# A change to a kernel

A Trainium2 kernel in Tile. Each change is traced through the code before it is run; then its result is given, and at the end why.

## The inputs

From the reference program:

~~~python
kernel_name = 'mk_seq_postln_d4_jaxref_r4_6b13e6'
~~~

The reference program's inputs, by name, type and shape:

~~~text
L0_attn_x: float32 [2, 1024, 1024]
L0_attn_Wqk_w: float32 [256, 1024]
L0_attn_Wqk_b: float32 [256]
L0_attn_Wv_w: float32 [128, 1024]
L0_attn_Wv_b: float32 [128]
L0_attn_Wo_w: float32 [1024, 128]
L0_attn_Wo_b: float32 [1024]
L0_ffn_up: float32 [16, 64, 256]
L0_ffn_down: float32 [16, 256, 64]
L0_ffn_perm: int32 [1024]
L1_attn_conv_w: float32 [3, 1024, 768]
L1_attn_conv_b: float32 [768]
L1_attn_wq: float32 [256, 16, 64]
L1_attn_bq: float32 [16, 64]
L1_attn_wk: float32 [256, 16, 64]
L1_attn_bk: float32 [16, 64]
L1_attn_wv: float32 [256, 16, 64]
L1_attn_bv: float32 [16, 64]
L1_attn_wo: float32 [16, 64, 256]
L1_attn_bo: float32 [256]
L1_attn_proj_w: float32 [256, 1024]
L1_attn_proj_b: float32 [1024]
L1_ffn_weight: float32 [1024, 1024]
L1_ffn_bias: float32 [1024]
L1_ffn_gate_w: float32 [8, 1024]
L1_ffn_in_channel_scale: float32 [8, 1024]
L1_ffn_out_channel_scale: float32 [8, 1024]
L2_attn_in_proj_w: float32 [1024, 4096]
L2_attn_conv_w: float32 [2048, 4]
L2_attn_conv_b: float32 [2048]
L2_attn_x_proj_w: float32 [96, 2048]
L2_attn_dt_proj_w: float32 [2048, 64]
L2_attn_dt_bias: float32 [2048]
L2_attn_A_log: float32 [2048, 16]
L2_attn_D_param: float32 [2048]
L2_attn_out_proj_w: float32 [1024, 2048]
L2_attn_dt_ln_w: float32 [64]
L2_attn_B_ln_w: float32 [16]
L2_attn_C_ln_w: float32 [16]
L2_ffn_w_packed: int32 [1024, 512]
L2_ffn_w_scales: float32 [1024, 8]
L2_ffn_perm: int32 [1024]
L2_ffn_bias: float32 [1024]
L3_attn_Wqkv: float32 [1024, 768]
L3_attn_bqkv: float32 [768]
L3_attn_Wo: float32 [256, 1024]
L3_attn_bo: float32 [1024]
L3_ffn_base_W: float32 [1024, 1024]
L3_ffn_base_b: float32 [1024]
L3_ffn_router_W: float32 [15, 1024]
L3_ffn_router_b: float32 [15]
L3_ffn_A: float32 [8, 16, 1024]
L3_ffn_B: float32 [8, 1024, 16]
L3_ffn_expert_map: int32 [15]
~~~

## The kernel

This version passes the check below. Parts that the changes do not touch are left out, as marked.

~~~python
import math
from contextlib import ExitStack
import concourse.bass as bass
import concourse.tile as tile
from concourse import mybir
from concourse.masks import make_identity
F = mybir.dt.float32
I = mybir.dt.int32
R = mybir.dt.float32r
AF = mybir.ActivationFunctionType
ALU = mybir.AluOpType
AX = mybir.AxisListType
PSUM = bass.MemoryType.PSUM
DRAM = bass.MemoryType.DRAM
P = 128
B = 2
S = 1024
D = 1024
NT = S // P
KD = D // P
HALF = 512
WB = 8
class Net:
    def __init__(self, ctx, tc, ins, out):
        self.tc, self.nc, self.i, self.out = tc, tc.nc, ins, out
        nc = self.nc
        self.const = ctx.enter_context(tc.tile_pool(name="const", bufs=1))
        self.wp = ctx.enter_context(tc.tile_pool(name="wp", bufs=WB))
        self.bp = ctx.enter_context(tc.tile_pool(name="bp", bufs=2))
        self.sp = ctx.enter_context(tc.tile_pool(name="sp", bufs=3))
        self.pp = ctx.enter_context(tc.tile_pool(name="pp", bufs=8, space=PSUM))
        self.dp = ctx.enter_context(tc.tile_pool(name="dp", bufs=1, space=DRAM))
# ... lines 33 to 35 left out
        self.x = c.tile([P, NT, D], F, name="x")
        self.xT = c.tile([P, KD, S + 2], F, name="xT")
        nc.gpsimd.memset(self.xT[:, :, 0:1], 0.0)
        nc.gpsimd.memset(self.xT[:, :, S + 1 : S + 2], 0.0)
        self.ident = c.tile([P, P], F, name="ident")
        make_identity(nc, self.ident)
        self.eps5 = c.tile([P, 1], F, name="eps5")
        nc.gpsimd.memset(self.eps5, 1e-5)
        self.eps6 = c.tile([P, 1], F, name="eps6")
        nc.gpsimd.memset(self.eps6, 1e-6)
        self.one = c.tile([P, 1], F, name="one")
        nc.gpsimd.memset(self.one, 1.0)
        self.sel = c.tile([P, 4, 32], F, name="sel")
        nc.sync.dma_start(self.sel, self.i["l2_sel"])
    def nm(self, s):
        self.count += 1
        return f"{s}_{self.count}"
    def ps(self):
        return self.pp.tile([P, HALF], F, tag="ps", name=self.nm("ps"))
    def small(self, shape, tag, dtype=F):
        return self.sp.tile(shape, dtype, tag=tag, name=self.nm(tag))
    def w(self, src=None, rows=P):
        t = self.wp.tile([P, 1024], F, tag="w", name=self.nm("w"))
        if src is not None:
            n = src.shape[-1]
            self.nc.sync.dma_start(t[:rows, :n], src)
        return t
    def param(self, pool, name, shape, dtype=F):
        t = pool.tile(shape, dtype, name=self.nm(name))
        self.nc.sync.dma_start(t, self.i[name])
        return t
    def row(self, name):
        t = self.bp.tile([P, D], F, tag="row", name=self.nm("row"))
        self.nc.sync.dma_start(t, self.i[name].partition_broadcast(P))
        return t
    def evac(self, out, in_):
        self.evacs += 1
        if self.evacs % 2:
            self.nc.vector.tensor_copy(out, in_)
        else:
            self.nc.scalar.copy(out, in_)
    def mm(self, out, pairs):
        n = len(pairs)
        for j, (lhsT, rhs) in enumerate(pairs):
            self.nc.tensor.matmul(out, lhsT, rhs, start=j == 0, stop=j == n - 1)
    def xcols(self, k, t0, n):
        return self.xT[:, k, 1 + t0 : 1 + t0 + n]
    def load_x(self, b):
        for tt in range(NT):
            self.nc.sync.dma_start(self.x[:, tt, :], self.i["x"][b, tt * P : (tt + 1) * P, :])
            self.to_xT(tt)
    def to_xT(self, tt):
        nc = self.nc
        for g in range(2):
            p = self.ps()
            for j in range(4):
                k = 4 * g + j
                nc.tensor.transpose(p[:, j * P : (j + 1) * P], self.x[:, tt, k * P : (k + 1) * P], self.ident)
            self.evac(
                self.xT[:, 4 * g : 4 * g + 4, 1 + tt * P : 1 + (tt + 1) * P],
                p.rearrange("p (k t) -> p k t", k=4),
            )
    def add_row(self, row):
        for tt in range(NT):
            self.nc.gpsimd.tensor_tensor(self.x[:, tt, :], self.x[:, tt, :], row, ALU.add)
    def add_x(self, tt, half, p):
        xs = self.x[:, tt, half * HALF : (half + 1) * HALF]
        self.nc.vector.tensor_tensor(xs, xs, p, ALU.add)
    def ln(self, tt):
        nc = self.nc
        st = self.small([P, 2, 6], "st")
        for h in range(2):
            nc.vector.bn_stats(st[:, h, :], self.x[:, tt, h * HALF : (h + 1) * HALF])
        mv = self.small([P, 2], "mv")
        nc.vector.bn_aggr(mv, st.rearrange("p a b -> p (a b)"))
        sd = self.small([P, 1], "sd")
        nc.scalar.activation(sd, mv[:, 1:2], AF.Sqrt, bias=self.eps5)
        rs = self.small([P, 1], "rs")
        nc.vector.reciprocal(rs, sd)
        nc.vector.tensor_scalar(self.x[:, tt, :], self.x[:, tt, :], mv[:, 0:1], rs, ALU.subtract, ALU.mult)
    def softmax_rows(self, t, shape, tag):
        nc = self.nc
        p, a, n = shape
        m = self.small([p, a], tag + "m")
        nc.vector.tensor_reduce(m, t, AX.X, ALU.max)
        nc.vector.tensor_tensor(t, t, m.unsqueeze(2).to_broadcast(shape), ALU.subtract)
        nc.scalar.activation(t, t, AF.Exp)
        s = self.small([p, a], tag + "s")
        nc.vector.tensor_reduce(s, t, AX.X, ALU.add)
        r = self.small([p, a], tag + "r")
        nc.vector.reciprocal(r, s)
        nc.vector.tensor_tensor(t, t, r.unsqueeze(2).to_broadcast(shape), ALU.mult)
    def l0_attn(self, b):
# ... lines 129 to 131 left out
        row = self.row("l0_bo")
        self.add_row(row)
        with self.tc.tile_pool(name=self.nm("l0a"), bufs=1) as lp, self.tc.tile_pool(name=self.nm("l0pt"), bufs=2) as ptp:
            bias = self.param(lp, "l0_bqkv", [P, 3])
            qT = lp.tile([P, 2, S], F, name=self.nm("qT"))
            kT = lp.tile([P, 2, S], F, name=self.nm("kT"))
            v = lp.tile([P, NT, 8, 32], F, name=self.nm("v"))
            ao = lp.tile([P, NT, P], F, name=self.nm("ao"))
# ... lines 140 to 143 left out
            nmax = [lp.tile([P, P], F, name=self.nm("nmax")) for _ in range(4)]
            for t in nmax:
                nc.gpsimd.memset(t, 0.0)
            for th in range(2):
                ts = slice(th * HALF, (th + 1) * HALF)
                for s, dst in ((0, qT), (1, kT), (2, v)):
# ... lines 150 to 153 left out
                    st = ptp.tile([P, HALF], F, tag="st", bufs=4, name=self.nm("st"))
# ... lines 155 to 166 left out
            for th in range(2):
# ... lines 168 to 191 left out
                for g in range(2):
                    po = self.ps()
                    for kt in range(NT):
# ... lines 195 to 204 left out
                        pt = ptp.tile([P, 4, HALF], F, tag="pt", bufs=3, name=self.nm("pt"))
# ... lines 206 to 215 left out
                    oT = ptp.tile([P, HALF], F, tag="oT", name=self.nm("oT"))
# ... lines 217 to 223 left out
                    on = ptp.tile([P, 16, 16], F, tag="on", name=self.nm("on"))
# ... lines 225 to 236 left out
                for tt in range(4 * th, 4 * th + 4):
                    p = self.ps()
                    nc.tensor.transpose(p[:, :P], ao[:, tt, :], self.ident)
                    aoT = ptp.tile([P, P], F, tag="aoT", name=self.nm("aoT"))
# ... lines 241 to 247 left out
    def l0_ffn(self, b):
# ... lines 249 to 251 left out
        xd = self.dp.tile([D, S], F, name=self.nm("xd"))
        yd = self.dp.tile([D, S], F, name=self.nm("yd"))
        with self.tc.tile_pool(name=self.nm("l0f"), bufs=1) as lp, self.tc.tile_pool(name=self.nm("l0g"), bufs=2) as gp:
# ... lines 255 to 257 left out
            for j in range(KD):
                t = lp.tile([P, S], F, tag="t", bufs=9, name=self.nm("t"))
# ... lines 260 to 262 left out
                o = gp.tile([P, S], F, tag="o", name=self.nm("o"))
                for th in range(2):
                    po = self.ps()
                    gl = gp.tile([P, 2, 2, HALF], F, tag="g", bufs=3, name=self.nm("g"))
# ... lines 267 to 297 left out
            for k in range(KD):
                t = lp.tile([P, S], F, tag="t", bufs=9, name=self.nm("t"))
# ... lines 300 to 311 left out
    def l1_attn(self, b):
        nc, i = self.nc, self.i
        row = self.row("l1_projb")
        self.add_row(row)
        with self.tc.tile_pool(name=self.nm("l1a"), bufs=1) as lp, self.tc.tile_pool(name=self.nm("l1s"), bufs=2) as spool:
# ... lines 317 to 320 left out
            mask = lp.tile([P, P], F, name=self.nm("mask"))
# ... lines 322 to 326 left out
            qkv = lp.tile([P, 6, S], F, name=self.nm("qkv"))
# ... lines 328 to 342 left out
            for th in range(2):
                ts = slice(th * HALF, (th + 1) * HALF)
                qh = lp.tile([P, 8, HALF], F, tag="qh", name=self.nm("qh"))
                kh = lp.tile([P, 8, HALF], F, tag="kh", name=self.nm("kh"))
                vh = lp.tile([P, 4, D], F, tag="vh", name=self.nm("vh"))
# ... lines 348 to 392 left out
                o2 = spool.tile([P, 2, HALF], F, tag="o2", bufs=1, name=self.nm("o2"))
# ... lines 394 to 417 left out
    def l1_softmax(self, p, mask, spool):
        nc = self.nc
        s = spool.tile([P, 4, P], F, tag="s", bufs=4, name=self.nm("s"))
# ... lines 421 to 423 left out
        nm = self.small([P, 4], "l1m")
        nc.vector.tensor_reduce(nm, s, AX.X, ALU.max, negate=True)
# ... lines 426 to 436 left out
        pt = spool.tile([P, HALF], F, tag="pt", bufs=4, name=self.nm("pt"))
        nc.vector.tensor_copy(pt, p)
        return pt
    def l1_ffn(self, b):
        nc, i = self.nc, self.i
        row = self.row("l1_fb")
        self.add_row(row)
        with self.tc.tile_pool(name=self.nm("l1f"), bufs=1) as lp, self.tc.tile_pool(name=self.nm("l1t"), bufs=2) as tp:
# ... lines 445 to 447 left out
            ws = lp.tile([P, KD, D], R, name=self.nm("ws"))
# ... lines 449 to 454 left out
            rt = lp.tile([P, NT, 8], F, name=self.nm("rt"))
            nc.vector.tensor_copy(rt, p[:, :64].rearrange("p (t e) -> p t e", e=8))
            self.softmax_rows(rt, [P, NT, 8], "l1f")
            rT = lp.tile([8, S], F, name=self.nm("rT"))
# ... lines 459 to 463 left out
            for th in range(2):
                hi = lp.tile([P, KD, HALF], R, tag="hi", name=self.nm("hi"))
                lo = lp.tile([P, KD, HALF], R, tag="lo", name=self.nm("lo"))
# ... lines 467 to 475 left out
                for q in range(4):
                    tt = 4 * th + q
                    for nh in range(2):
# ... lines 479 to 481 left out
                        os = tp.tile([P, HALF], F, tag="os", name=self.nm("os"))
                        nc.scalar.copy(os, p)
                        p = self.ps()
                        self.mm(
                            p, [(t[:, k, q * P : (q + 1) * P], ws[:, k, ns]) for k in range(KD) for t in (hi, lo)]
                        )
                        nc.vector.tensor_tensor(os, os, p, ALU.mult)
                        self.add_x(tt, nh, os)
                    self.ln(tt)
                    self.to_xT(tt)
    def l2_attn(self, b):
        nc, i = self.nc, self.i
        NCH, N, NR = 16, 16, 64
        NF = NR + 2 * N
        with (
            self.tc.tile_pool(name=self.nm("l2a"), bufs=1) as lp,
            self.tc.tile_pool(name=self.nm("l2q"), bufs=3) as qp,
            self.tc.tile_pool(name=self.nm("l2t"), bufs=2) as tp,
        ):
            cw = self.param(lp, "l2_convw", [P, NCH, 4])
            cb = self.param(lp, "l2_convb", [P, NCH])
            dtb = self.param(lp, "l2_dtb", [P, NCH])
            dpar = self.param(lp, "l2_D", [P, NCH])
            A = self.param(lp, "l2_Alog", [P, NCH * N])
            nc.scalar.activation(A, A, AF.Exp)
            nc.vector.tensor_scalar(A, A, -1.0, None, ALU.mult)
            lnw = lp.tile([P, NF], F, name=self.nm("lnw"))
            nc.sync.dma_start(lnw, i["l2_lnw"].partition_broadcast(P))
            wx = lp.tile([P, NCH * NF], F, name=self.nm("wx"))
            for j in range(2):
                nc.sync.dma_start(wx[:, j * 8 * NF : (j + 1) * 8 * NF], i["l2_xp"][j])
            wd = [self.w(i["l2_dtw"][j], NR) for j in range(2)]
            hist = lp.tile([P, NCH, 3], F, name=self.nm("hist"))
            nc.gpsimd.memset(hist, 0.0)
            hst = lp.tile([P, NCH * N], F, name=self.nm("hst"))
            def tmp(tag, bufs=2, n=HALF):
                return tp.tile([P, n], F, tag=tag, bufs=bufs, name=self.nm(tag))
            def dram(tag, n=HALF):
                return [self.dp.tile([P, n], F, name=self.nm(tag)) for _ in range(NCH)]
            xcd, szd, ddd, yd = [[dram(t, n) for _ in range(2)] for t, n in
                                 (("xcd", HALF), ("szd", HALF), ("ddd", 2 * HALF), ("yd", HALF))]
            px = {}
            def l2_in(u, c):
                u0 = u * HALF
                w = self.w(i["l2_in"][c])
                p = self.ps()
                self.mm(p, [(w[:, k * P : (k + 1) * P], self.xcols(k, u0, HALF)) for k in range(KD)])
                xp = tmp("xp", n=HALF + 3)
                nc.gpsimd.tensor_copy(xp[:, 0:3], hist[:, c, :])
                nc.scalar.copy(xp[:, 3:], p)
                nc.gpsimd.tensor_copy(hist[:, c, :], xp[:, HALF:])
                w = self.w(i["l2_in"][16 + c])
                p = self.ps()
                self.mm(p, [(w[:, k * P : (k + 1) * P], self.xcols(k, u0, HALF)) for k in range(KD)])
                acc = tmp("xo")
                nc.scalar.activation(acc, xp[:, 0:HALF], AF.Identity, scale=cw[:, c, 0:1], bias=cb[:, c : c + 1])
                for k in range(1, 4):
                    nc.vector.scalar_tensor_tensor(
                        acc, xp[:, k : k + HALF], cw[:, c, k : k + 1], acc, ALU.mult, ALU.add
                    )
                nc.scalar.activation(acc, acc, AF.Silu)
                nc.sync.dma_start(xcd[u][c][:], acc)
                sz = tmp("zo")
                nc.scalar.activation(sz, p, AF.Silu)
                nc.sync.dma_start(szd[u][c][:], sz)
                if c == 0:
                    px[u] = self.ps()
                nc.tensor.matmul(
                    px[u][:NF, :], wx[:, c * NF : (c + 1) * NF], acc, start=c == 0, stop=c == NCH - 1
                )
            def l2_norm(u):
                raw = tmp("xo")
                nc.scalar.copy(raw[:NF, :], px[u][:NF, :])
                p = self.ps()
                for tt in range(4):
                    nc.tensor.transpose(
                        p[:, tt * NF : (tt + 1) * NF], raw[:NF, tt * P : (tt + 1) * P], self.ident[:NF, :NF]
                    )
                pT = self.ps()
                pn = tmp("pn", 1, 4 * NF)
                nc.scalar.activation(pn, p[:, : 4 * NF], AF.Square)
                ss = self.small([P, 4, 3], "ss")
                parts = ((0, NR), (NR, N), (NR + N, N))
                pnv, pv = [t.rearrange("p (t f) -> p t f", f=NF) for t in (pn, p[:, : 4 * NF])]
                for j, (lo, n) in enumerate(parts):
                    nc.vector.tensor_reduce(ss[:, :, j], pnv[:, :, lo : lo + n], AX.X, ALU.add)
                nc.scalar.activation(ss[:, :, 0:1], ss[:, :, 0:1], AF.Sqrt, bias=self.eps6, scale=1.0 / NR)
                nc.scalar.activation(ss[:, :, 1:3], ss[:, :, 1:3], AF.Sqrt, bias=self.eps6, scale=1.0 / N)
                rr = self.small([P, 4, 3], "rr")
                nc.vector.reciprocal(rr, ss)
                for tt in range(4):
                    for j, (lo, n) in enumerate(parts):
                        nc.vector.scalar_tensor_tensor(
                            pnv[:, tt, lo : lo + n], pv[:, tt, lo : lo + n], rr[:, tt, j : j + 1],
                            lnw[:, lo : lo + n], ALU.mult, ALU.mult,
                        )
                    nc.tensor.transpose(pT[:NF, tt * P : (tt + 1) * P], pnv[:, tt, :], self.ident)
                dbc = tp.tile([NF, HALF], F, tag="dbc", bufs=1, name=self.nm("dbc"))
                nc.vector.tensor_copy(dbc, pT[:NF, :])
                bcd = self.dp.tile([2 * N, HALF], F, name=self.nm("bcd"))
                nc.sync.dma_start(bcd[:], dbc[NR:NF, :])
                br, cr = tmp("br", 1), tmp("cr", 1)
                for t, r0 in ((br, 0), (cr, N)):
                    nc.sync.dma_start(t, bcd[r0 : r0 + N, :].unsqueeze(1).to_broadcast([N, 8, HALF]))
                return dbc, br, cr
            def l2_dt(u, c, dbc):
                p = self.ps()
                nc.tensor.matmul(
                    p, wd[c // 8][:NR, (c % 8) * P : (c % 8 + 1) * P], dbc[0:NR, :], start=True, stop=True
                )
                xc = tmp("xi")
                nc.sync.dma_start(xc, xcd[u][c][:])
                e, one, lg = tmp("e", 1), tmp("one", 1), tmp("lg", 1)
                dd = tmp("dd", n=2 * HALF)
                dt, dtx = dd[:, 0:HALF], dd[:, HALF:]
                nc.scalar.activation(e, p, AF.Abs, bias=dtb[:, c : c + 1])
                nc.scalar.activation(e, e, AF.Exp, scale=-1.0)
                nc.vector.tensor_scalar(dt, p, dtb[:, c : c + 1], 0.0, ALU.add, ALU.max)
                nc.scalar.activation(one, e, AF.Identity, bias=self.one)
                nc.scalar.activation(lg, one, AF.Ln)
                nc.vector.scalar_tensor_tensor(e, one, 1.0, e, ALU.subtract, ALU.subtract)
                nc.gpsimd.tensor_tensor(lg, lg, e, ALU.subtract)
                nc.gpsimd.tensor_tensor(dt, dt, lg, ALU.add)
                nc.gpsimd.tensor_tensor(dtx, dt, xc, ALU.mult)
                nc.sync.dma_start(ddd[u][c][:], dd)
            def l2_scan(u, c, br, cr):
                xc, sz = tmp("xs"), tmp("zs")
                nc.sync.dma_start(xc, xcd[u][c][:])
                nc.sync.dma_start(sz, szd[u][c][:])
                py = self.ps()
                rows = ddd[u][c].rearrange("(j q d) t -> q d j t", j=4, q=4)
                for q in range(4):
                    dt = qp.tile([P, 4, HALF], F, tag="dt", bufs=2, name=self.nm("dt"))
                    h = qp.tile([P, 4, HALF], F, tag="h", name=self.nm("h"))
                    for t, t0 in ((dt, 0), (h, HALF)):
                        for j in range(4):
                            nc.sync.dma_start(
                                t[:, j], rows[q][:, j, t0 : t0 + HALF].unsqueeze(0).to_broadcast([N, 8, HALF])
                            )
                    nc.gpsimd.tensor_tensor(h, h, br.unsqueeze(1).to_broadcast([P, 4, HALF]), ALU.mult)
                    g0 = c * 16 + 4 * q
                    for j in range(4):
                        dA = self.ps()
                        nc.scalar.activation(dA, dt[:, j, :], AF.Exp, scale=A[:, g0 + j : g0 + j + 1])
                        nc.vector.tensor_tensor_scan(
                            h[:, j, :], dA, h[:, j, :], hst[:, g0 + j : g0 + j + 1] if u else 0.0, ALU.mult, ALU.add
                        )
                    if u == 0:
                        nc.scalar.copy(hst[:, g0 : g0 + 4], h[:, :, HALF - 1])
                    nc.vector.tensor_tensor(h, h, cr.unsqueeze(1).to_broadcast([P, 4, HALF]), ALU.mult)
                    for j in range(4):
                        r = slice(32 * j, 32 * j + 32)
                        nc.tensor.matmul(py[r, :], self.sel[:, q, :], h[:, j, :], start=q == 0, stop=q == 3)
                nc.vector.scalar_tensor_tensor(xc, xc, dpar[:, c : c + 1], py, ALU.mult, ALU.add)
                nc.vector.tensor_tensor(xc, xc, sz, ALU.mult)
                nc.sync.dma_start(yd[u][c][:], xc)
            def l2_out(u):
                for nh in range(2):
                    acc = [self.ps() for _ in range(4)]
                    for c2 in range(NCH // 2):
                        w = self.w(i["l2_out"][nh, c2])
                        y = self.w()
                        for cc in range(2):
                            nc.sync.dma_start(y[:, cc * HALF : (cc + 1) * HALF], yd[u][2 * c2 + cc][:])
                        for cc in range(2):
                            c = 2 * c2 + cc
                            for tt in range(4):
                                nc.tensor.matmul(
                                    acc[tt],
                                    y[:, cc * HALF + tt * P : cc * HALF + (tt + 1) * P],
                                    w[:, cc * HALF : (cc + 1) * HALF],
                                    start=c == 0,
                                    stop=c == NCH - 1,
                                )
                    for tt in range(4):
                        self.add_x(4 * u + tt, nh, acc[tt])
                for tt in range(4):
                    self.ln(4 * u + tt)
                    self.to_xT(4 * u + tt)
            for c in range(NCH):
                l2_in(0, c)
            nbc = l2_norm(0)
            for u in range(2):
                dbc, br, cr = nbc
                l2_dt(u, 0, dbc)
                for c in range(NCH):
                    if c < NCH - 1:
                        l2_dt(u, c + 1, dbc)
                    l2_scan(u, c, br, cr)
                    if u == 0:
                        l2_in(1, c)
                if u == 0:
                    nbc = l2_norm(1)
                l2_out(u)
    def l2_dequant(self):
        nc, i = self.nc, self.i
        self.wq = self.dp.tile([D, D], F, name="wq")
        with self.tc.tile_pool(name="deq", bufs=1) as lp:
            idx = self.param(lp, "l2_perm", [P, 4, 2], I)
            for c in range(4):
                sc = self.w()
                for g in range(2):
                    nc.sync.dma_start(
                        sc[64 * g : 64 * g + 64, :], i["l2_scales"][2 * c + g].partition_broadcast(64)
                    )
                pk = lp.tile([P, D], I, tag="pk", name=self.nm("pk"))
                nc.sync.dma_start(pk, i["l2_packed"][c * P : (c + 1) * P, :])
                for s in range(2):
                    q = lp.tile([P, D], I, tag="q", name=self.nm("q"))
                    if s == 0:
                        nc.vector.tensor_scalar(q, pk, 15, None, ALU.bitwise_and)
                    else:
                        nc.vector.tensor_scalar(q, pk, 4, 15, ALU.logical_shift_right, ALU.bitwise_and)
                    f = self.w()
                    nc.vector.scalar_tensor_tensor(f, q, 8.0, sc, ALU.subtract, ALU.mult)
                    nc.gpsimd.indirect_dma_start(
                        out=self.wq[:],
                        out_offset=bass.IndirectOffsetOnAxis(ap=idx[:, c, s : s + 1], axis=0),
                        in_=f,
                        in_offset=None,
                    )
    def l2_ffn(self, b):
        row = self.row("l2_fb")
        self.add_row(row)
        wt = [self.w(self.wq[k * P : (k + 1) * P, :]) for k in range(KD)]
        for tt in range(NT):
            for nh in range(2):
                p = self.ps()
                self.mm(p, [(self.xcols(k, tt * P, P), wt[k][:, nh * HALF : (nh + 1) * HALF]) for k in range(KD)])
                self.add_x(tt, nh, p)
            self.ln(tt)
            self.to_xT(tt)
    def l3_attn(self, b):
        nc, i = self.nc, self.i
        row = self.row("l3_bo")
        self.add_row(row)
        wt = [self.w(i["l3_wqkv"][k]) for k in range(KD)]
        with self.tc.tile_pool(name=self.nm("l3a"), bufs=1) as lp, self.tc.tile_pool(name=self.nm("l3p"), bufs=2) as tp:
            bqk = self.param(lp, "l3_bqk", [P, 4])
            bv = lp.tile([P, 256], F, name=self.nm("bv"))
            nc.sync.dma_start(bv, i["l3_bv"].partition_broadcast(P))
            qk = lp.tile([P, 4, S], F, name=self.nm("qk"))
            v = lp.tile([P, NT, 256], F, name=self.nm("v"))
# ... lines 725 to 738 left out
            for th in range(2):
                pt = lp.tile([P, NT, HALF], F, tag="pt", bufs=2, name=self.nm("pt"))
                rinv = lp.tile([P, 4], F, tag="rinv", bufs=2, name=self.nm("rinv"))
                for q in range(4):
# ... lines 743 to 756 left out
                    pr = tp.tile([P, S], F, tag="pr", name=self.nm("pr"))
# ... lines 758 to 772 left out
                oT = tp.tile([P, 2, HALF], F, tag="oT", bufs=1, name=self.nm("oT"))
# ... lines 774 to 789 left out
    def l3_ffn(self, b):
        nc, i = self.nc, self.i
        NR = 15
        row = self.row("l3_fb")
        self.add_row(row)
        with self.tc.tile_pool(name=self.nm("l3f"), bufs=1) as lp:
            rw = self.param(lp, "l3_rw", [P, KD, NR])
            rb = lp.tile([P, NR], F, name=self.nm("rb"))
            nc.sync.dma_start(rb, i["l3_rb"].partition_broadcast(P))
            mp = self.param(lp, "l3_map", [NR, 1], I)
            mf = lp.tile([NR, 1], F, name=self.nm("mf"))
            nc.vector.tensor_copy(mf, mp)
            ei = lp.tile([NR, 8, 16], I, name=self.nm("ei"))
            nc.gpsimd.iota(ei, pattern=[[1, 8], [0, 16]], base=0, channel_multiplier=0)
            oh = lp.tile([NR, P], F, name=self.nm("oh"))
            nc.vector.tensor_copy(oh, ei.rearrange("p a b -> p (a b)"))
            nc.vector.tensor_scalar(oh, oh, mf, None, ALU.is_equal)
            before = lp.tile([P, NR, NR], F, name=self.nm("before"))
# ... lines 808 to 815 left out
            pr = lp.tile([P, NT, NR], F, name=self.nm("pr"))
# ... lines 817 to 826 left out
            gt = lp.tile(sh, F, name=self.nm("gt"))
            eq = lp.tile(sh, F, name=self.nm("eq"))
# ... lines 829 to 833 left out
            rank = lp.tile([P, NT, NR], F, name=self.nm("rank"))
            nc.vector.tensor_reduce(rank, gt, AX.X, ALU.add)
            nc.vector.scalar_tensor_tensor(pr, rank, 7.5, pr, ALU.is_lt, ALU.mult)
            prT = lp.tile([NR, S], F, name=self.nm("prT"))
# ... lines 838 to 843 left out
            hT = lp.tile([P, S], F, name=self.nm("hT"))
# ... lines 845 to 854 left out
            for tt in range(NT):
# ... lines 856 to 865 left out
                nc.sync.dma_start(self.out[b, tt * P : (tt + 1) * P, :], self.x[:, tt, :])
def net_kernel(tc, ins, out):
    with ExitStack() as ctx:
        net = Net(ctx, tc, ins, out)
# ... lines 870 to 879 left out
def layouts(g):
    import numpy as np
    c = np.ascontiguousarray
    def rows(w, per):
        k, n = w.shape
        return c(w.reshape(k // (per * P), per, P, n).transpose(0, 2, 1, 3).reshape(-1, P, per * n))
    def cols(v):
        return c(v.reshape(-1, P).T)
    o = {"x": c(g("L0_attn_x"))}
    w = g("L0_attn_Wqk_w").reshape(P, 2, D)
    bias = g("L0_attn_Wqk_b").reshape(P, 2)
# ... lines 891 to 898 left out
    cw = g("L1_attn_conv_w").reshape(3, KD, P, 6, P)
# ... lines 900 to 911 left out
    o["l1_fb"] = c(g("L1_ffn_bias"))
    o["l1_gate"] = rows(g("L1_ffn_gate_w").T, 8)[0].reshape(P, KD, 8)
    o["l1_ics"] = c(g("L1_ffn_in_channel_scale"))
    o["l1_ocs"] = c(g("L1_ffn_out_channel_scale"))
    w = g("L2_attn_in_proj_w").reshape(KD, P, 32, P)
    o["l2_in"] = c(w.transpose(2, 1, 0, 3).reshape(32, P, 1024))
    o["l2_convw"] = c(g("L2_attn_conv_w").reshape(16, P, 4).transpose(1, 0, 2))
    o["l2_convb"] = cols(g("L2_attn_conv_b"))
    o["l2_xp"] = rows(g("L2_attn_x_proj_w").T, 8)
    o["l2_dtw"] = c(g("L2_attn_dt_proj_w").T.reshape(64, 2, 1024).transpose(1, 0, 2))
    o["l2_dtb"] = cols(g("L2_attn_dt_bias"))
    o["l2_Alog"] = c(g("L2_attn_A_log").reshape(16, 4, 4, 8, 16).transpose(4, 3, 0, 2, 1).reshape(P, 256))
    eye = np.eye(32, dtype=np.float32).reshape(4, 8, 32)
    o["l2_sel"] = c(np.tile(eye.transpose(1, 0, 2), (16, 1, 1)))
    o["l2_D"] = cols(g("L2_attn_D_param"))
    w = g("L2_attn_out_proj_w").T.reshape(8, 2, P, 2, HALF)
    o["l2_out"] = c(w.transpose(3, 0, 2, 1, 4).reshape(2, 8, P, 1024))
    o["l2_lnw"] = np.concatenate([g("L2_attn_dt_ln_w"), g("L2_attn_B_ln_w"), g("L2_attn_C_ln_w")])
    o["l2_packed"] = c(g("L2_ffn_w_packed").T)
    o["l2_scales"] = c(g("L2_ffn_w_scales").T)
    o["l2_perm"] = c(g("L2_ffn_perm").reshape(4, P, 2).transpose(1, 0, 2))
    o["l2_fb"] = c(g("L2_ffn_bias"))
    o["l3_wqkv"] = rows(g("L3_attn_Wqkv"), 1)
    o["l3_bqk"] = cols(g("L3_attn_bqkv")[:512])
    o["l3_bv"] = c(g("L3_attn_bqkv")[512:])
    o["l3_wo"] = rows(g("L3_attn_Wo"), 1)
    o["l3_bo"] = c(g("L3_attn_bo"))
    o["l3_fw"] = rows(g("L3_ffn_base_W").T, 1)
# ... lines 940 to 946 left out
def kernel(**inputs):
# ... lines 948 to 952 left out
    ins = {
        name: nc.dram_tensor(name, a.shape, mybir.dt.from_np(a.dtype), kind="ExternalInput").ap()
        for name, a in arrays.items()
    }
    out = nc.dram_tensor("out", (B, S, D), F, kind="ExternalOutput").ap()
# ... lines 958 to 962 left out
~~~

## The check

Each version is built for the chip and then run in the instruction-level simulator with its race detector on. The run must end, and the outputs must be finite and agree with the reference within bounds. A version can fail by a data race, a semaphore race, a deadlock, NaN or inf, wrong values, a read of memory that it has not written, or a refusal by the build. The simulator fills memory that was never written with NaN and refuses most reads of bytes that still belong to an earlier tile. Tile gives a tile its slot at its first write; tiles of one tag take their slots in the order in which the code first writes them, while other ready work may be reordered; a deadlock over slots is found when the kernel is built.

## Change 1, to the kernel above

~~~diff
--- before.py
+++ after.py
@@ -493,6 +493,7 @@
         nc, i = self.nc, self.i
         NCH, N, NR = 16, 16, 64
         NF = NR + 2 * N
+        SL = 8 * NCH
         with (
             self.tc.tile_pool(name=self.nm("l2a"), bufs=1) as lp,
             self.tc.tile_pool(name=self.nm("l2q"), bufs=3) as qp,
@@ -511,44 +512,57 @@
             for j in range(2):
                 nc.sync.dma_start(wx[:, j * 8 * NF : (j + 1) * 8 * NF], i["l2_xp"][j])
             wd = [self.w(i["l2_dtw"][j], NR) for j in range(2)]
+            w = self.w(i["l2_rep"])
+            rep = lp.tile([P, 8, P], R, name=self.nm("rep"))
+            nc.scalar.copy(rep.rearrange("p g n -> p (g n)"), w)
             hist = lp.tile([P, NCH, 3], F, name=self.nm("hist"))
             nc.gpsimd.memset(hist, 0.0)
             hst = lp.tile([P, NCH * N], F, name=self.nm("hst"))
             def tmp(tag, bufs=2, n=HALF):
                 return tp.tile([P, n], F, tag=tag, bufs=bufs, name=self.nm(tag))
-            def dram(tag, n=HALF):
-                return [self.dp.tile([P, n], F, name=self.nm(tag)) for _ in range(NCH)]
-            xcd, szd, ddd, yd = [[dram(t, n) for _ in range(2)] for t, n in
-                                 (("xcd", HALF), ("szd", HALF), ("ddd", 2 * HALF), ("yd", HALF))]
-            px = {}
-            def l2_in(u, c):
-                u0 = u * HALF
-                w = self.w(i["l2_in"][c])
-                p = self.ps()
-                self.mm(p, [(w[:, k * P : (k + 1) * P], self.xcols(k, u0, HALF)) for k in range(KD)])
+            def dram(tag, shape, dtype=F):
+                return [[self.dp.tile(shape, dtype, name=self.nm(tag)) for _ in range(NCH)] for _ in range(2)]
+            xcd, szd, yd = [dram(t, [P, HALF]) for t in ("xcd", "szd", "yd")]
+            dxd = dram("dxd", [32, 4, HALF])
+            hld = dram("hld", [P, 2, HALF])
+            px, norms, hl, hs, dA, py = {}, {}, {}, {}, {}, {}
+            late = {}
+            def at(k, f, *args):
+                late.setdefault(k, []).append((f, args))
+            def l2_x(u, c, p):
                 xp = tmp("xp", n=HALF + 3)
-                nc.gpsimd.tensor_copy(xp[:, 0:3], hist[:, c, :])
+                nc.scalar.copy(xp[:, 0:3], hist[:, c, :])
                 nc.scalar.copy(xp[:, 3:], p)
-                nc.gpsimd.tensor_copy(hist[:, c, :], xp[:, HALF:])
-                w = self.w(i["l2_in"][16 + c])
-                p = self.ps()
-                self.mm(p, [(w[:, k * P : (k + 1) * P], self.xcols(k, u0, HALF)) for k in range(KD)])
+                nc.scalar.copy(hist[:, c, :], xp[:, HALF:])
+                nc.scalar.activation(p, xp[:, 0:HALF], AF.Identity, scale=cw[:, c, 0:1], bias=cb[:, c : c + 1])
+                return xp
+            def l2_taps(c, p, xp):
+                for k in range(1, 4):
+                    nc.vector.scalar_tensor_tensor(p, xp[:, k : k + HALF], cw[:, c, k : k + 1], p, ALU.mult, ALU.add)
+            def l2_silu(u, c, p, zo):
                 acc = tmp("xo")
-                nc.scalar.activation(acc, xp[:, 0:HALF], AF.Identity, scale=cw[:, c, 0:1], bias=cb[:, c : c + 1])
-                for k in range(1, 4):
-                    nc.vector.scalar_tensor_tensor(
-                        acc, xp[:, k : k + HALF], cw[:, c, k : k + 1], acc, ALU.mult, ALU.add
-                    )
-                nc.scalar.activation(acc, acc, AF.Silu)
+                nc.scalar.activation(acc, p, AF.Silu)
+                nc.scalar.activation(zo, zo, AF.Silu)
                 nc.sync.dma_start(xcd[u][c][:], acc)
-                sz = tmp("zo")
-                nc.scalar.activation(sz, p, AF.Silu)
-                nc.sync.dma_start(szd[u][c][:], sz)
+                nc.sync.dma_start(szd[u][c][:], zo)
+                return acc
+            def l2_px(u, c, acc):
                 if c == 0:
                     px[u] = self.ps()
                 nc.tensor.matmul(
                     px[u][:NF, :], wx[:, c * NF : (c + 1) * NF], acc, start=c == 0, stop=c == NCH - 1
                 )
+            def l2_in(u, c):
+                u0 = u * HALF
+                pz, p = self.ps(), self.ps()
+                for t, m in ((pz, 16), (p, 0)):
+                    w = self.w(i["l2_in"][m + c])
+                    self.mm(t, [(w[:, k * P : (k + 1) * P], self.xcols(k, u0, HALF)) for k in range(KD)])
+                xp = l2_x(u, c, p)
+                zo = tmp("zo")
+                nc.scalar.copy(zo, pz)
+                l2_taps(c, p, xp)
+                l2_px(u, c, l2_silu(u, c, p, zo))
             def l2_norm(u):
                 raw = tmp("xo")
                 nc.scalar.copy(raw[:NF, :], px[u][:NF, :])
@@ -557,7 +571,6 @@
                     nc.tensor.transpose(
                         p[:, tt * NF : (tt + 1) * NF], raw[:NF, tt * P : (tt + 1) * P], self.ident[:NF, :NF]
                     )
-                pT = self.ps()
                 pn = tmp("pn", 1, 4 * NF)
                 nc.scalar.activation(pn, p[:, : 4 * NF], AF.Square)
                 ss = self.small([P, 4, 3], "ss")
@@ -567,6 +580,7 @@
                     nc.vector.tensor_reduce(ss[:, :, j], pnv[:, :, lo : lo + n], AX.X, ALU.add)
                 nc.scalar.activation(ss[:, :, 0:1], ss[:, :, 0:1], AF.Sqrt, bias=self.eps6, scale=1.0 / NR)
                 nc.scalar.activation(ss[:, :, 1:3], ss[:, :, 1:3], AF.Sqrt, bias=self.eps6, scale=1.0 / N)
+                nc.scalar.preload_act_table_set("natural_log_exp_and_others")
                 rr = self.small([P, 4, 3], "rr")
                 nc.vector.reciprocal(rr, ss)
                 for tt in range(4):
@@ -575,67 +589,256 @@
                             pnv[:, tt, lo : lo + n], pv[:, tt, lo : lo + n], rr[:, tt, j : j + 1],
                             lnw[:, lo : lo + n], ALU.mult, ALU.mult,
                         )
+                pT = self.ps()
+                for tt in range(4):
                     nc.tensor.transpose(pT[:NF, tt * P : (tt + 1) * P], pnv[:, tt, :], self.ident)
-                dbc = tp.tile([NF, HALF], F, tag="dbc", bufs=1, name=self.nm("dbc"))
-                nc.vector.tensor_copy(dbc, pT[:NF, :])
+                dbc = tp.tile([NF, HALF], F, tag="dbc", bufs=2, name=self.nm("dbc"))
+                nc.scalar.copy(dbc, pT[:NF, :])
                 bcd = self.dp.tile([2 * N, HALF], F, name=self.nm("bcd"))
                 nc.sync.dma_start(bcd[:], dbc[NR:NF, :])
-                br, cr = tmp("br", 1), tmp("cr", 1)
+                br, cr = tmp("br"), tmp("cr", 1)
                 for t, r0 in ((br, 0), (cr, N)):
                     nc.sync.dma_start(t, bcd[r0 : r0 + N, :].unsqueeze(1).to_broadcast([N, 8, HALF]))
-                return dbc, br, cr
-            def l2_dt(u, c, dbc):
+                norms[u] = [dbc, br, cr, None]
+            def l2_cr(u):
+                norms[u][3] = self.ps()
+                nc.scalar.copy(norms[u][3], norms[u][2])
+            def l2_dt(u, c, k):
                 p = self.ps()
                 nc.tensor.matmul(
-                    p, wd[c // 8][:NR, (c % 8) * P : (c % 8 + 1) * P], dbc[0:NR, :], start=True, stop=True
+                    p, wd[c // 8][:NR, (c % 8) * P : (c % 8 + 1) * P], norms[u][0][0:NR, :], start=True, stop=True
                 )
-                xc = tmp("xi")
+                xc = tmp("xi", 1)
                 nc.sync.dma_start(xc, xcd[u][c][:])
                 e, one, lg = tmp("e", 1), tmp("one", 1), tmp("lg", 1)
-                dd = tmp("dd", n=2 * HALF)
-                dt, dtx = dd[:, 0:HALF], dd[:, HALF:]
-                nc.scalar.activation(e, p, AF.Abs, bias=dtb[:, c : c + 1])
-                nc.scalar.activation(e, e, AF.Exp, scale=-1.0)
-                nc.vector.tensor_scalar(dt, p, dtb[:, c : c + 1], 0.0, ALU.add, ALU.max)
-                nc.scalar.activation(one, e, AF.Identity, bias=self.one)
-                nc.scalar.activation(lg, one, AF.Ln)
-                nc.vector.scalar_tensor_tensor(e, one, 1.0, e, ALU.subtract, ALU.subtract)
-                nc.gpsimd.tensor_tensor(lg, lg, e, ALU.subtract)
-                nc.gpsimd.tensor_tensor(dt, dt, lg, ALU.add)
-                nc.gpsimd.tensor_tensor(dtx, dt, xc, ALU.mult)
-                nc.sync.dma_start(ddd[u][c][:], dd)
-            def l2_scan(u, c, br, cr):
-                xc, sz = tmp("xs"), tmp("zs")
+                dt, dtx = lg, xc
+                hi = tp.tile([P, HALF], R, tag="hi", bufs=1, name=self.nm("hi"))
+                lo = tp.tile([P, HALF], R, tag="lo", bufs=1, name=self.nm("lo"))
+                def act1():
+                    nc.scalar.activation(e, p, AF.Abs, bias=dtb[:, c : c + 1])
+                    nc.scalar.activation(e, e, AF.Exp, scale=-1.0)
+                def act2():
+                    nc.vector.tensor_scalar(p, p, dtb[:, c : c + 1], 0.0, ALU.add, ALU.max)
+                    nc.scalar.activation(one, e, AF.Identity, bias=self.one)
+                    nc.scalar.activation(lg, one, AF.Ln)
+                def pool1():
+                    nc.gpsimd.tensor_scalar(one, one, 1.0, None, ALU.subtract)
+                    nc.gpsimd.tensor_tensor(e, e, one, ALU.subtract)
+                    nc.gpsimd.tensor_tensor(lg, lg, e, ALU.add)
+                def sum1():
+                    nc.vector.tensor_tensor(dt, lg, p, ALU.add)
+                def parts():
+                    nc.scalar.copy(hi, dt)
+                    nc.gpsimd.tensor_tensor(dtx, dt, xc, ALU.mult)
+                    for j in range(4):
+                        nc.sync.dma_start(dxd[u][c][:, j, :], dtx[32 * j : 32 * j + 32, :])
+                def low():
+                    nc.gpsimd.tensor_tensor(lo, dt, hi.bitcast(F), ALU.subtract)
+                    for s, t in ((0, hi), (1, lo)):
+                        nc.sync.dma_start(hld[u][c][:, s, :], t.bitcast(F))
+                def load():
+                    t = qp.tile([P, 2, HALF], F, tag="hl", bufs=2, name=self.nm("hl"))
+                    for s in range(2):
+                        nc.sync.dma_start(
+                            t[64 * s : 64 * s + 64], hld[u][c][:, s, :].rearrange("(a r) t -> r a t", a=2)
+                        )
+                    hl[u, c] = t
+                for n, f in enumerate((act1, act2, pool1, sum1, parts, low)):
+                    at(k + 1 + n, f)
+                at(k + 8, load)
+            def of(k):
+                return k // SL, k % SL // 8, k % 8 // 2, k % 2
+            def rows(k):
+                u, c, q, jj = of(k)
+                h = qp.tile([P, 2, HALF], F, tag="h", bufs=9, name=self.nm("h"))
+                src = dxd[u][c][8 * q : 8 * q + 8, 2 * jj : 2 * jj + 2, :].rearrange("d j t -> d (j t)")
+                nc.sync.dma_start(
+                    h.rearrange("p j t -> p (j t)"), src.unsqueeze(0).to_broadcast([N, 8, 2 * HALF])
+                )
+                hs[k] = h
+            def times_b(k):
+                nc.gpsimd.tensor_tensor(
+                    hs[k], hs[k], norms[of(k)[0]][1].unsqueeze(1).to_broadcast([P, 2, HALF]), ALU.mult
+                )
+            def decay(k, m):
+                u, c, q, jj = of(k)
+                dA[k, m] = self.ps()
+                nc.tensor.matmul(dA[k, m], rep[:, 4 * m + q, :], hl[u, c][:, jj, :].bitcast(R), start=True, stop=True)
+                g = 16 * c + 4 * q + 2 * jj + m
+                nc.scalar.activation(dA[k, m], dA[k, m], AF.Exp, scale=A[:, g : g + 1])
+            def scan(k, m):
+                u, c, q, jj = of(k)
+                g = 16 * c + 4 * q + 2 * jj + m
+                nc.vector.tensor_tensor_scan(
+                    hs[k][:, m, :], dA.pop((k, m)), hs[k][:, m, :], hst[:, g : g + 1] if u else 0.0, ALU.mult, ALU.add
+                )
+            def keep(k):
+                u, c, q, jj = of(k)
+                if u == 0:
+                    g = 16 * c + 4 * q + 2 * jj
+                    nc.scalar.copy(hst[:, g : g + 2], hs[k][:, :, HALF - 1])
+            def times_c(k):
+                nc.vector.tensor_tensor(
+                    hs[k], hs[k], norms[of(k)[0]][3].unsqueeze(1).to_broadcast([P, 2, HALF]), ALU.mult
+                )
+            def states(k):
+                u, c, q, _ = of(k)
+                if q == 0:
+                    py[u, c] = self.ps()
+                for j in range(4):
+                    nc.tensor.matmul(
+                        py[u, c][32 * j : 32 * j + 32, :], self.sel[:, q, :], hs[k - 1 + j // 2][:, j % 2, :],
+                        start=q == 0, stop=q == 3,
+                    )
+            def y_in(k):
+                u, c = k // SL, k % SL // 8
+                xc, sz = tmp("xs", 1), tmp("zs", 1)
                 nc.sync.dma_start(xc, xcd[u][c][:])
                 nc.sync.dma_start(sz, szd[u][c][:])
-                py = self.ps()
-                rows = ddd[u][c].rearrange("(j q d) t -> q d j t", j=4, q=4)
-                for q in range(4):
-                    dt = qp.tile([P, 4, HALF], F, tag="dt", bufs=2, name=self.nm("dt"))
-                    h = qp.tile([P, 4, HALF], F, tag="h", name=self.nm("h"))
-                    for t, t0 in ((dt, 0), (h, HALF)):
-                        for j in range(4):
-                            nc.sync.dma_start(
-                                t[:, j], rows[q][:, j, t0 : t0 + HALF].unsqueeze(0).to_broadcast([N, 8, HALF])
-                            )
-                    nc.gpsimd.tensor_tensor(h, h, br.unsqueeze(1).to_broadcast([P, 4, HALF]), ALU.mult)
-                    g0 = c * 16 + 4 * q
-                    for j in range(4):
-                        dA = self.ps()
-                        nc.scalar.activation(dA, dt[:, j, :], AF.Exp, scale=A[:, g0 + j : g0 + j + 1])
-                        nc.vector.tensor_tensor_scan(
-                            h[:, j, :], dA, h[:, j, :], hst[:, g0 + j : g0 + j + 1] if u else 0.0, ALU.mult, ALU.add
+                return xc, sz
+            def y_out(k, xc, sz):
+                u, c = k // SL, k % SL // 8
+                p = py.pop((u, c))
+                nc.vector.scalar_tensor_tensor(p, xc, dpar[:, c : c + 1], p, ALU.mult, ALU.add)
+                nc.vector.tensor_tensor(sz, sz, p, ALU.mult)
+                nc.sync.dma_start(yd[u][c][:], sz)
+            def ins(u, k0):
+                def one(u, c):
+                    u0 = u * HALF
+                    w = {}
+                    def load():
+                        for m in (16, 0):
+                            w[m] = self.w(i["l2_in"][m + c])
+                    def call(m, k, now):
+                        if k == 0:
+                            w[m, 0] = self.ps()
+                        p = w[m, 0]
+                        nc.tensor.matmul(
+                            p, w[m][:, k * P : (k + 1) * P], self.xcols(k, u0, HALF), start=k == 0, stop=k == KD - 1
                         )
-                    if u == 0:
-                        nc.scalar.copy(hst[:, g0 : g0 + 4], h[:, :, HALF - 1])
-                    nc.vector.tensor_tensor(h, h, cr.unsqueeze(1).to_broadcast([P, 4, HALF]), ALU.mult)
-                    for j in range(4):
-                        r = slice(32 * j, 32 * j + 32)
-                        nc.tensor.matmul(py[r, :], self.sel[:, q, :], h[:, j, :], start=q == 0, stop=q == 3)
-                nc.vector.scalar_tensor_tensor(xc, xc, dpar[:, c : c + 1], py, ALU.mult, ALU.add)
-                nc.vector.tensor_tensor(xc, xc, sz, ALU.mult)
-                nc.sync.dma_start(yd[u][c][:], xc)
-            def l2_out(u):
+                        if k == KD - 1 and m:
+                            def z():
+                                w["z"] = tmp("zo")
+                                nc.scalar.copy(w["z"], p)
+                            at(now + 1, z)
+                        elif k == KD - 1:
+                            def x():
+                                w["x"] = l2_x(u, c, p)
+                            at(now + 1, x)
+                            at(now + 2, lambda: l2_taps(c, p, w["x"]))
+                            def s():
+                                w["s"] = l2_silu(u, c, p, w["z"])
+                                nc.scalar.preload_act_table_set("natural_log_exp_and_others")
+                            at(now + 3, s)
+                            at(now + 5, lambda: l2_px(u, c, w["s"]))
+                            if c == NCH - 1:
+                                at(now + 6, l2_norm, u)
+                                for c1 in range(2):
+                                    at(now + 8 + 8 * c1, l2_dt, u, c1, now + 8 + 8 * c1)
+                    return load, [(call, m, k) for m in (16, 0) for k in range(KD)]
+                return [one(u, c) for c in range(NCH)]
+            def outs(u):
+                w = {}
+                def load(nh, pr, c2):
+                    wt = self.w(i["l2_out"][nh, c2])
+                    y = self.w()[:, :HALF].rearrange("p (c t) -> p c t", c=2)
+                    for cc in range(2):
+                        nc.sync.dma_start(y[:, cc, :], yd[u][2 * c2 + cc][:, pr * 2 * P : (pr + 1) * 2 * P])
+                    w["w", nh, pr, c2] = wt, y
+                def call(nh, pr, c2, cc, t, now):
+                    if c2 == 0 and cc == 0:
+                        w[nh, pr, t] = self.ps()
+                    p = w[nh, pr, t]
+                    wt, y = w["w", nh, pr, c2]
+                    last = c2 == NCH // 2 - 1 and cc == 1
+                    nc.tensor.matmul(
+                        p, y[:, cc, t * P : (t + 1) * P], wt[:, cc * HALF : (cc + 1) * HALF],
+                        start=c2 == 0 and cc == 0, stop=last,
+                    )
+                    if last:
+                        at(now + 1, self.add_x, 4 * u + 2 * pr + t, nh, p)
+                gap = [(None,)] * 6
+                return [
+                    (
+                        lambda v=(nh, pr, c2): load(*v),
+                        gap * (c2 == 0) + [(call, nh, pr, c2, cc, t) for cc in range(2) for t in range(2)],
+                    )
+                    for pr in range(2) for nh in range(2) for c2 in range(NCH // 2)
+                ]
+            for c in range(NCH):
+                l2_in(0, c)
+            BEFORE = 16
+            with self.tc.manual_schedule():
+                fill = []
+                for n, (load, calls) in enumerate(ins(1, 0)):
+                    fill.append((load, calls))
+                todo, ahead = [], []
+                def take(units, lead):
+                    for n, (load, calls) in enumerate(units):
+                        ahead.append((len(todo) - lead, load))
+                        todo.extend(calls)
+                take(fill, 20)
+                taken = 0
+                l2_norm(0)
+                l2_dt(0, 0, -BEFORE)
+                for k in range(-BEFORE, 2 * SL + 6):
+                    if k == -BEFORE + 8:
+                        l2_dt(0, 1, k)
+                    if k == SL + 12:
+                        take(outs(0), 8)
+                    if k == -1 or k == SL:
+                        l2_cr(max(k, 0) // SL)
+                    n = 4 if k < -1 else 2
+                    batch = []
+                    for _ in range(n):
+                        while ahead and ahead[0][0] <= taken:
+                            ahead.pop(0)[1]()
+                        if taken < len(todo):
+                            batch.append(todo[taken])
+                            taken += 1
+                    def pe(last=False):
+                        while batch and (last or len(batch) > n - 1):
+                            f, *args = batch.pop(0)
+                            if f:
+                                f(*args, k)
+                    live = 0 <= k < 2 * SL
+                    if 0 <= k + 6 < 2 * SL:
+                        rows(k + 6)
+                    if 0 <= k + 2 < 2 * SL:
+                        times_b(k + 2)
+                    if 0 <= k - 1 < 2 * SL:
+                        keep(k - 1)
+                    pe()
+                    for m in range(2):
+                        if live:
+                            scan(k, m)
+                        if 0 <= k + 1 < 2 * SL:
+                            decay(k + 1, m)
+                        if m:
+                            break
+                        if k % 2 == 1 and 0 <= k - 2 < 2 * SL:
+                            states(k - 2)
+                        for f, args in late.pop(k, []):
+                            f(*args)
+                        pe(True)
+                    if 0 <= k - 1 < 2 * SL:
+                        times_c(k - 1)
+                    if live and k % 8 == 4:
+                        v = y_in(k)
+                        at(k + 5, lambda k=k, v=v: y_out(k, *v))
+                    if live and k % 8 == 0:
+                        c = k % SL // 8
+                        if c < NCH - 2:
+                            l2_dt(k // SL, c + 2, k)
+                while late:
+                    for f, args in late.pop(min(late)):
+                        f(*args)
+            def tail(u, first):
+                if first:
+                    for tt in range(4):
+                        self.ln(4 * u + tt)
+                        self.to_xT(4 * u + tt)
+                    return
                 for nh in range(2):
                     acc = [self.ps() for _ in range(4)]
                     for c2 in range(NCH // 2):
@@ -658,21 +861,8 @@
                 for tt in range(4):
                     self.ln(4 * u + tt)
                     self.to_xT(4 * u + tt)
-            for c in range(NCH):
-                l2_in(0, c)
-            nbc = l2_norm(0)
-            for u in range(2):
-                dbc, br, cr = nbc
-                l2_dt(u, 0, dbc)
-                for c in range(NCH):
-                    if c < NCH - 1:
-                        l2_dt(u, c + 1, dbc)
-                    l2_scan(u, c, br, cr)
-                    if u == 0:
-                        l2_in(1, c)
-                if u == 0:
-                    nbc = l2_norm(1)
-                l2_out(u)
+            tail(0, True)
+            tail(1, False)
     def l2_dequant(self):
         nc, i = self.nc, self.i
         self.wq = self.dp.tile([D, D], F, name="wq")
@@ -922,6 +1112,7 @@
     o["l2_dtb"] = cols(g("L2_attn_dt_bias"))
     o["l2_Alog"] = c(g("L2_attn_A_log").reshape(16, 4, 4, 8, 16).transpose(4, 3, 0, 2, 1).reshape(P, 256))
     eye = np.eye(32, dtype=np.float32).reshape(4, 8, 32)
+    o["l2_rep"] = c(np.tile(np.eye(64, dtype=np.float32).reshape(64, 8, 1, 8).repeat(16, 2).reshape(64, 1024), (2, 1)))
     o["l2_sel"] = c(np.tile(eye.transpose(1, 0, 2), (16, 1, 1)))
     o["l2_D"] = cols(g("L2_attn_D_param"))
     w = g("L2_attn_out_proj_w").T.reshape(8, 2, P, 2, HALF)
~~~

### Trace

1. The diff, in its order.
 - `SL = 8 * NCH` is 128.
 - `rep` [P,8,P] in R is filled from `l2_rep`. Buffers `ddd` give way to `dxd` [32,4,512] and `hld` [P,2,512].
 - `late` and `at` hold closures by step. `l2_in` splits into `l2_x`, `l2_taps`, `l2_silu` and `l2_px`, with the conv in PSUM.
 - `l2_norm` moves `pT`, preloads a table set, gives `dbc` and `br` two buffers, and fills `norms`. `l2_cr` copies `cr` to PSUM.
 - `l2_dt` becomes six staged closures plus `load`. Tags `xi`, `e`, `one`, `lg`, `hi` and `lo` have one buffer each; `hl` has two.
 - The scan splits into `rows` (`h`, 9 buffers), `times_b`, `decay`, `scan`, `keep`, `times_c`, `states`, `y_in` and `y_out`.
 - `ins` and `outs` make units of matmul calls, and a `manual_schedule` loop over `k` from -16 to 261 issues them. `tail` ends the function. `layouts` gains `l2_rep`.

2. `rep` values. `l2_rep` is eye(64) as (64,8,1,8), repeated 16 times on axis 2, flattened to 64 × 1024 and tiled to 128 rows. Row r = 8g+d is one in block g at columns 16 copies × 8. `load` puts rows `a r` so that partition 64s + r has slot a = source row 64a + r of part s. `decay` uses block 4m+q with slot jj, so it selects source row 64jj + 32m + 8q + d = 32(2jj+m) + 8q + d and adds hi and lo. That is the old `(j q d)` row with j = 2jj+m, and `g = 16c+4q+2jj+m` agrees with the old index. Does rounding `dt` to R lose it? `lo` holds the remainder, so no.

3. The softplus rewrite. `one` becomes 1+e, `lg` is its log, `one` then loses 1, and `e - one` is added to `lg`. The old code subtracted (one-1-e), which is the same value. `dt = lg + max(...)` is unchanged. The Pool instructions touch only SBUF, and `sum1`, which reads PSUM `p`, is on VectorE. The Trainium skill says a VectorE instruction may take at most one tensor input from PSUM. Here `dt, lg, p` has one, `l2_taps` has `xp` and `p`, `y_out` has `xc` and `p`, and `times_c` has `hs` and the PSUM copy. All are legal.

4. PSUM slots, eight of tag `ps`. In a middle step with `ins` running: `cr` 1, `py` 1, `dA` 2, the `l2_dt` tile 1, `px[1]` 1, and `pz` with `p`, or `p` with the next `pz`, 2. The sum is 8. `py[u,c]` is popped at step 8c+9 and the next begins at 8c+11, so it stays at one. With `outs`: 1+1+2+1+2 = 7. Steady counts fit.

5. Slots of `wp`, eight. `wd` holds 2. With lead 20, unit n+2 is loaded at call 16n+12 while `w[0]` of n and both tiles of n+1 are held, which gives 5+2 = 7. For `outs`, n+2 loads at the start of n, after the last call of n-1, which gives 6+2 = 8. This closes.

6. Tag `h`, 9 buffers. At step 3, `rows(9)` comes first. hs[0] to hs[8] are already written, and hs[0] is last read by `states(1)`, later in step 3. The load waits on a matmul that comes later in the text but on another engine. That matmul needs `py`, `sel`, hs[0] and hs[1] and no later SP DMA, so under order per engine the wait can be met. Under strict global order it could not. How strict `manual_schedule` is cannot be settled from the printed lines, so this stays a possibility.

7. When do the `l2_dt` calls fall? For u=0 they are c=0 at -16, c=1 at -8, then `l2_dt(k // SL, c + 2, k)` at `k % 8 == 0`, so c=15 is issued at k=104 (c=13, 13 < 14). For u=1, c=0 and 1 are at `now + 8` and `now + 16`, where `now` is the step of the last `ins` call. Units: 16 × 16 = 256 calls, with no gaps put in `fill`. Steps -16 to -2 are 15 steps of 4, making 60; step -1 makes 62; step 0 makes 64; step k gives 64+2k. The 256th call is in step 96, so `now` = 96.

8. Hence `at(102, l2_norm, 1)`, `at(104, l2_dt, 1, 0, 104)` and `at(112, l2_dt, 1, 1, 112)`. In step 104 the `late` list runs `l2_dt(1, 0, 104)`, and at the end of the same step the loop runs `l2_dt(0, 15, 104)`. Two staged chains start in one step, both with closures at 105 to 110, while their tags have one buffer.

9. Does the single buffer survive that? Take `xi`. The first chain's `nc.sync.dma_start(xc, xcd[1][0])` takes the slot. The second chain's `nc.sync.dma_start(xc, xcd[0][15])` follows on the same SP queue and needs the slot back. The first tile's last readers are the four `nc.sync.dma_start(dxd[u][c][:, j, :], dtx[...])` of `parts`, at step 109, later on that same SP queue. With the queue in written order, the second load waits for DMAs behind it.

10. The same on ScalarE with `e`. `late[105]` holds act1 of the first chain, then act1 of the second. The second writes a new `e`, and the first `e` is read by `pool1` at step 107. That `pool1` needs `one` and `lg` from the first chain's act2 at 106, which are ScalarE instructions behind the waiting one. The Trainium skill calls the ScalarE queue strict FIFO. This is a second closed cycle, independent of DMA order. Could reordering rescue it? Only if ready work passes the blocked instruction on its own engine; the block is entered as `manual_schedule`, which fixes the order.

11. Other chains: steps 96 (c=14) and 104 are 8 apart and the last stage is at k+6, so those close. `l2_dt(1,1,112)` meets no other call, since c=14 fails `c < NCH - 2`. The collision is at 104 only.

12. Weighing. The operand rules, the replication and the values close, and PSUM and `wp` fit exactly. The doubled `l2_dt` at step 104 gives waits that close on themselves in both SP and ScalarE order, and `h` at step 3 may do so earlier under a stricter order. Both end as a slot deadlock found while building. The remaining doubt is whether the scheduler still lets ready work pass inside the manual block. The forecast is a deadlock.

Verdict before the run: it deadlocks (chance of passing: 10 in 100).

### Result

The version deadlocked.

~~~text
DeadlockException: Deadlock detected!
Tile row_3196_13277 (needed by I-13278, InstDMACopy from kernel.py::69) is waiting for a slot of tag 'row' of pool 'bp' (bufs=2); all of that tag's slots are held by row_2952_12185, row_3025_12547.
Tile e_2162_8698 (needed by I-8720, InstActivation from kernel.py::618) is waiting for a slot of tag 'e' of pool 'l2t_1250' (bufs=1); all of that tag's slots are held by e_2153_8681.
Tile xi_2161_8696 (needed by I-8697, InstDMACopy from kernel.py::612) is waiting for a slot of tag 'xi' of pool 'l2t_1250' (bufs=1); all of that tag's slots are held by xi_2152_8679.
If the tiles on a line above must be live at the same time, raise bufs= for their tag or give some of them another tag.
  line 1149, in kernel: with tile.TileContext(nc) as tc:
~~~

## Trying a fix

Steps 8 to 10 found this: `xi_2152` and `e_2153` belong to `l2_dt(1, 0, 104)`, `xi_2161` and `e_2162` to `l2_dt(0, 15, 104)`; the `row` line follows from it. The repair must give each chain its own eighth step: 112 and 120 are free.

~~~diff
--- before.py
+++ after.py
@@ -735,5 +735,5 @@
                                 at(now + 6, l2_norm, u)
                                 for c1 in range(2):
-                                    at(now + 8 + 8 * c1, l2_dt, u, c1, now + 8 + 8 * c1)
+                                    at(now + 16 + 8 * c1, l2_dt, u, c1, now + 16 + 8 * c1)
                     return load, [(call, m, k) for m in (16, 0) for k in range(KD)]
                 return [one(u, c) for c in range(NCH)]
~~~

The chains now start at 104, 112, 120 and 128, so each finishes its staged work by start + 6 before the next begins. The `hl` loads fall at 112, 120, 128 and 136, each after the older slot's last `decay` at 110, 118, 126 and 134. Rows for step 128 are read at 122, after `parts` at 117. PSUM has room, as `px[1]` is gone by then. The remaining risk is a race or a later slot fault that the deadlock hid. Chance of passing: 84 in 100.

The patched version passed the check.

The pass confirms that starts at 104, 112, 120 and 128 leave no closed wait on the one-buffer tags; the patched version was not run on a chip. It cures the fault and gives up eight steps of lead for chains (1, 0) and (1, 1). "finishes its staged work by start + 6" is too early: `load` comes at start + 8 and touches `hl`. The offset 16 still rests on `now` being 96.

## Why change 1 failed

The rule is Tile's slot rule plus the block's fixed order: a tile's first write waits for its slot, and neither an instruction that would free the slot nor one that it needs may stand behind that write on the same engine. The code and the message show it. The first kernel also had one-buffer `e`, but there each chain was written whole before the next.

On a chip. The build stops while the instructions are being ordered, so no program exists and nothing reaches a chip.

The trace in hindsight. Steps 7 to 10 decided it, and they hold: 64 calls by step 0, the 256th in step 96, the doubled call in step 104, and the cycles on `xi` and `e`. The names fit the order as well: between the two chains lie one `hl`, one `dA` and one `p` name. Step 11 is false where it puts the last stage at k+6: `load` comes at k+8. That stage uses only `hl`, which has two buffers, so the collision is still at 104 only.

Step 6 left the nine `h` buffers open, as a guess about how strict the block is. The message lists no `h`, and the patched version keeps those lines and builds, so that doubt closes. Step 12's doubt, whether ready work may pass the blocked instructions, is answered by the stop. The `row` line was not forecast; it went away with the collision.

To carry over. When a chain is cut into stages queued for later steps in a fixed order, compute the start step of every call site, including those set from another counter, and check for each one-buffer tag that no read or write of the earlier chain's tile, and nothing which that read or write needs, stands behind the later chain's first write on the same engine. Starts farther apart than the last stage that reads or writes the tag are enough for this.
